# A change to a kernel

A Trainium2 kernel in Tile for eight cores. Each change is traced through the code before it is run; then its result is given, and at the end why.

## The inputs

From the reference program:

~~~python
kernel_name = 'mk_xattn_seq_d1_seqx_r2_9a43aa'
~~~

The reference program's inputs, by name, type and shape, before any split over the cores:

~~~text
x: bfloat16 [8, 512, 1024]
ctx_2048: bfloat16 [8, 512, 1024]
mask_Bx1xSxS2_ff0: bfloat16 [8, 1, 512, 512]
L0_xattn_Wq: bfloat16 [1024, 1024]
L0_xattn_bq: bfloat16 [1024]
L0_xattn_Wk: bfloat16 [1024, 256]
L0_xattn_bk: bfloat16 [256]
L0_xattn_Wv: bfloat16 [1024, 256]
L0_xattn_bv: bfloat16 [256]
L0_xattn_Wo: bfloat16 [1024, 1024]
L0_xattn_bo: bfloat16 [1024]
L0_xattn_gamma: bfloat16 [1024]
L0_xattn_beta: bfloat16 [1024]
~~~

## The kernel

This version passes the check below.

~~~python
import concourse.bass as bass
import concourse.tile as tile
from concourse import mybir
F32 = mybir.dt.float32
BF16 = mybir.dt.bfloat16
ACT = mybir.ActivationFunctionType
ALU = mybir.AluOpType
AX = mybir.AxisListType
CORES = ("core_a", "core_b", "hbm")
def input_shard_spec():
    return {
        "x": (CORES, None, None),
        "ctx_2048": (CORES, None, None),
        "mask_Bx1xSxS2_ff0": (CORES, None, None, None),
    }
def kernel(tc, ins, outs):
    nc = tc.nc
    out = outs[0]
    x = ins["x"]
    ctx = ins["ctx_2048"]
    mask = ins["mask_Bx1xSxS2_ff0"]
    Wq, bq = ins["L0_xattn_Wq"], ins["L0_xattn_bq"]
    Wk, bk = ins["L0_xattn_Wk"], ins["L0_xattn_bk"]
    Wv, bv = ins["L0_xattn_Wv"], ins["L0_xattn_bv"]
    Wo, bo = ins["L0_xattn_Wo"], ins["L0_xattn_bo"]
    gamma, beta = ins["L0_xattn_gamma"], ins["L0_xattn_beta"]
    SCALE = 1.0 / (32.0 ** 0.5)
    EPS = 1e-6
    from contextlib import ExitStack
    es = ExitStack()
    with es:
        P1 = es.enter_context(tc.sbuf_pool(name="persist", bufs=1))
        WK = es.enter_context(tc.sbuf_pool(name="work", bufs=2))
        PS_S = es.enter_context(tc.psum_pool(name="ps_s", bufs=2))
        PS_M = es.enter_context(tc.psum_pool(name="ps_m", bufs=2))
        xT = P1.tile([128, 8, 512], BF16, name="xT")
        cT = P1.tile([128, 8, 512], BF16, name="cT")
        wq = P1.tile([128, 8, 1024], BF16, name="wq")
        wqr = P1.tile([128, 8, 1024], BF16, name="wqr")
        wk = P1.tile([128, 8, 256], BF16, name="wk")
        wv = P1.tile([128, 8, 256], BF16, name="wv")
        wo = P1.tile([128, 8, 1024], BF16, name="wo")
        qT = P1.tile([128, 8, 512], BF16, name="qT")
        kT = P1.tile([128, 2, 512], BF16, name="kT")
        v1 = P1.tile([128, 4, 8, 33], BF16, name="v1")
        em = P1.tile([128, 4, 512], BF16, name="em")
        mk = P1.tile([128, 4, 512], BF16, name="mk")
        xr = P1.tile([128, 4, 1024], BF16, name="xr")
        brow = P1.tile([10, 128], BF16, name="brow")
        bqk = P1.tile([128, 10], F32, name="bqk")
        bqt, bkt = bqk[:, 0:8], bqk[:, 8:10]
        bvb = P1.tile([128, 256], BF16, name="bvb")
        bob = P1.tile([128, 1024], BF16, name="bob")
        gab = P1.tile([128, 1024], BF16, name="gab")
        beb = P1.tile([128, 1024], BF16, name="beb")
        ident = P1.tile([128, 128], BF16, name="ident")
        recip = P1.tile([128, 4, 32], F32, name="recip")
        nhalf = P1.tile([128, 1], F32, name="nhalf")
        from concourse.masks import make_identity
        make_identity(nc, ident[:])
        nc.vector.memset(nhalf[:], -0.5)
        nc.vector.memset(v1[:, :, :, 32:33], 1.0)
        nc.sync.dma_start_transpose(out=cT[:], in_=ctx[0])
        nc.scalar.dma_start(out=wk[:], in_=Wk.rearrange("(b p) n -> p b n", p=128))
        nc.sync.dma_start_transpose(out=xT[:], in_=x[0])
        nc.scalar.dma_start(out=wqr[:, :, 0:512], in_=Wq[:, 0:512].rearrange("(b p) n -> p b n", p=128))
        for a in range(2):
            nc.gpsimd.dma_start(
                out=brow[a * 4:a * 4 + 4, :].rearrange("j (g d) -> j g d", g=4),
                in_=bq[a * 512:(a + 1) * 512].rearrange("(g j d) -> j g d", g=4, j=4))
        nc.gpsimd.dma_start(out=brow[8:10, :], in_=bk.rearrange("(a r) -> a r", a=2))
        nc.scalar.dma_start(out=mk[:], in_=mask[0, 0].rearrange("(c p) s -> p c s", p=128))
        nc.scalar.dma_start(out=wv[:], in_=Wv.rearrange("(b p) n -> p b n", p=128))
        nc.scalar.dma_start(out=bvb[:], in_=bv[:].partition_broadcast(128))
        nc.scalar.dma_start(out=wqr[:, :, 512:1024], in_=Wq[:, 512:1024].rearrange("(b p) n -> p b n", p=128))
        nc.sync.dma_start(out=xr[:], in_=x[0].rearrange("(c p) n -> p c n", p=128))
        nc.sync.dma_start(out=bob[:], in_=bo[:].partition_broadcast(128))
        nc.sync.dma_start(out=wo[:], in_=Wo.rearrange("(b p) n -> p b n", p=128))
        nc.sync.dma_start(out=gab[:], in_=gamma[:].partition_broadcast(128))
        nc.sync.dma_start(out=beb[:], in_=beta[:].partition_broadcast(128))
        rmax = P1.tile([128, 4], F32, name="rmax")
        nmax = P1.tile([128, 4], F32, name="nmax")
        emn = P1.tile([128, 4, 512], BF16, name="emn")
        nc.vector.tensor_reduce(out=rmax[:], in_=mk[:], op=ALU.max, axis=AX.X)
        nc.vector.tensor_scalar(out=nmax[:], in0=rmax[:], scalar1=-1.0, scalar2=None, op0=ALU.mult)
        for lc in range(4):
            nc.scalar.activation(emn[:, lc, :], mk[:, lc, :], ACT.Exp, bias=nmax[:, lc:lc + 1], scale=1.0)
        def misc(dt=F32, n=512):
            return PS_M.tile([128, n], dt, name="misc", tag="misc")
        pb = misc(BF16, 1024)
        nc.tensor.transpose(pb[:, 0:10], brow[:], ident[0:10, 0:10])
        nc.vector.tensor_copy(out=bqk[:], in_=pb[:, 0:10])
        for hf in range(2):
            pt = misc(BF16, 1024)
            for c2 in range(2):
                for lc in range(4):
                    c = hf * 2 + c2
                    nc.tensor.transpose(pt[:, (c2 * 4 + lc) * 128:(c2 * 4 + lc + 1) * 128],
                                        emn[:, lc, c * 128:(c + 1) * 128], ident[:])
            nc.vector.tensor_copy(out=em[:, hf * 2:hf * 2 + 2, :].rearrange("p c l -> p (c l)"), in_=pt[:])
        def proj_k(a):
            ps = misc()
            for b in range(8):
                nc.tensor.matmul(ps[:], wk[:, b, a * 128:(a + 1) * 128], cT[:, b, :], start=b == 0, stop=b == 7)
            nc.vector.tensor_scalar(out=kT[:, a, :], in0=ps[:], scalar1=bkt[:, a:a + 1], scalar2=None, op0=ALU.add)
        def proj_q(a, j):
            ps = misc()
            for b in range(8):
                w = wq[:, b, a * 512 + j * 128:a * 512 + (j + 1) * 128]
                nc.tensor.matmul(ps[:], w, xT[:, b, :], start=b == 0, stop=b == 7)
            nc.vector.tensor_scalar(out=qT[:, a * 4 + j, :], in0=ps[:], scalar1=bqt[:, a * 4 + j:a * 4 + j + 1],
                                    scalar2=None, op0=ALU.add)
        def proj_v(c):
            ps = misc()
            for b in range(8):
                nc.tensor.matmul(ps[:, 0:256], cT[:, b, c * 128:(c + 1) * 128], wv[:, b, :], start=b == 0, stop=b == 7)
            nc.vector.tensor_tensor(out=v1[:, c, :, 0:32], in0=ps[:, 0:256].rearrange("p (g d) -> p g d", d=32),
                                    in1=bvb[:].rearrange("p (g d) -> p g d", d=32), op=ALU.add)
        def perm_q(a, eng):
            for b2 in range(2):
                B = slice(b2 * 4, b2 * 4 + 4)
                src = wqr[:, B, a * 512:(a + 1) * 512].rearrange("p b (g j d) -> p b g j d", g=4, j=4)
                dst = wq[:, B, a * 512:(a + 1) * 512].rearrange("p b (j g d) -> p b g j d", g=4, j=4)
                for j in range(4):
                    eng.tensor_copy(out=dst[:, :, :, j, :], in_=src[:, :, :, j, :])
        perm_q(0, nc.vector)
        perm_q(1, nc.vector)
        proj_k(0)
        for j in range(4):
            proj_q(0, j)
        for c in range(4):
            proj_v(c)
        proj_k(1)
        for j in range(4):
            proj_q(1, j)
        GROUPS = [(0, 3), (3, 6), (6, 9), (9, 12), (12, 14), (14, 16)]
        def attn_unit(lc, a, o):
            L = slice(lc * 128, (lc + 1) * 128)
            pt = WK.tile([128, 16, 512], BF16, name="pt", tag="pt")
            for (t0, t1) in GROUPS:
                sp = PS_S.tile([128, 3, 512], F32, name="sp", tag="sp")
                for t in range(t0, t1):
                    c, g = divmod(t, 4)
                    r = slice(32 * g, 32 * g + 32)
                    nc.tensor.matmul(sp[:, t - t0, :], kT[r, a, c * 128:(c + 1) * 128],
                                     qT[r, a * 4:a * 4 + 4, L], start=True, stop=True)
                nc.scalar.activation(pt[:, t0:t1, :], sp[:, 0:t1 - t0, :], ACT.Exp, scale=SCALE)
            for c in range(4):
                v = pt[:, c * 4:c * 4 + 4, :].rearrange("p g (j l) -> p (g j) l", j=4)
                e = em[:, c, L].unsqueeze(1).to_broadcast([128, 16, 128])
                eng = nc.gpsimd if c == 3 else nc.vector
                eng.tensor_tensor(out=v, in0=v, in1=e, op=ALU.mult)
            for gp in range(2):
                ps = misc()
                for hh in range(8):
                    g, j = gp * 2 + hh // 4, hh % 4
                    for c in range(4):
                        nc.tensor.matmul(ps[:, hh * 33:hh * 33 + 33],
                                         pt[:, c * 4 + g, j * 128:(j + 1) * 128], v1[:, c, a * 4 + g, :],
                                         start=c == 0, stop=c == 3)
                h0 = a * 16 + gp * 8
                pv = ps[:, 0:264].rearrange("p (h e) -> p h e", e=33)
                nc.vector.reciprocal(recip[:, lc, h0:h0 + 8], pv[:, :, 32])
                nc.vector.tensor_tensor(out=o[:, h0 * 32:(h0 + 8) * 32].rearrange("p (h d) -> p h d", d=32),
                                        in0=pv[:, :, 0:32],
                                        in1=recip[:, lc, h0:h0 + 8].unsqueeze(2).to_broadcast([128, 8, 32]),
                                        op=ALU.mult)
        def out_chunk(lc, o):
            tp = misc(BF16, 1024)
            for b in range(8):
                nc.tensor.transpose(tp[:, b * 128:(b + 1) * 128], o[:, b * 128:(b + 1) * 128], ident[:])
            oT = WK.tile([128, 8, 128], BF16, name="oT", tag="oT")
            nc.vector.tensor_copy(out=oT[:].rearrange("p b l -> p (b l)"), in_=tp[:])
            y = WK.tile([128, 1024], F32, name="y", tag="y")
            xb = WK.tile([128, 1024], F32, name="xb", tag="xb")
            nc.gpsimd.tensor_tensor(out=xb[:], in0=xr[:, lc, :], in1=bob[:], op=ALU.add)
            st = WK.tile([128, 2, 6], F32, name="st", tag="st")
            for n in range(2):
                N = slice(n * 512, (n + 1) * 512)
                ps = misc()
                for b in range(8):
                    nc.tensor.matmul(ps[:], oT[:, b, :], wo[:, b, N], start=b == 0, stop=b == 7)
                nc.vector.tensor_tensor(out=y[:, N], in0=ps[:], in1=xb[:, N], op=ALU.add)
                nc.vector.bn_stats(out=st[:, n, :], in_=y[:, N])
            mv = WK.tile([128, 2], F32, name="mv", tag="mv")
            nc.vector.bn_aggr(out=mv[:], in_=st[:].rearrange("p a b -> p (a b)"))
            ve = WK.tile([128, 1], F32, name="ve", tag="ve")
            nc.vector.tensor_scalar(out=ve[:], in0=mv[:, 1:2], scalar1=EPS, scalar2=None, op0=ALU.add)
            rs = WK.tile([128, 1], F32, name="rs", tag="rs")
            nc.gpsimd.tensor_tensor(out=rs[:], in0=ve[:], in1=nhalf[:], op=ALU.pow)
            yo = WK.tile([128, 1024], BF16, name="yo", tag="yo")
            z = yo
            nc.vector.tensor_scalar(out=z[:], in0=y[:], scalar1=mv[:, 0:1], scalar2=rs[:],
                                    op0=ALU.subtract, op1=ALU.mult)
            nc.vector.tensor_tensor(out=z[:], in0=z[:], in1=gab[:], op=ALU.mult)
            nc.vector.tensor_tensor(out=yo[:], in0=z[:], in1=beb[:], op=ALU.add)
            return yo
        for lc in range(4):
            o = WK.tile([128, 1024], BF16, name="o", tag="o")
            for a in range(2):
                attn_unit(lc, a, o)
            yo = out_chunk(lc, o)
            every = WK.tile([128, 8, 1024], BF16, name="every", tag="every")
            with tc.collective(replica_groups=[list(range(8))], shared_outs=[every[:]], sems=1) as cc:
                (recv,) = cc.sems
                inc = cc.remote_dma_broadcast_einops(every[:], yo[:], remote_sem=recv,
                                                     repeat="R p f -> S p R f")
                cc.wait_inc(recv, inc, acquire=[every[:]])
            nc.sync.dma_start(out=out[:, lc * 128:(lc + 1) * 128, :].rearrange("r p f -> p r f"),
                              in_=every[:])
~~~

## The check

Each version is built for the chip and then run in the instruction-level simulator with its race detector on. The run must end, and the outputs must be finite and agree with the reference within bounds. A version can fail by a data race, a semaphore race, a deadlock, NaN or inf, wrong values, a read of memory that it has not written, or a refusal by the build. The simulator fills memory that was never written with NaN and refuses most reads of bytes that still belong to an earlier tile. Tile gives a tile its slot at its first write; tiles of one tag take their slots in the order in which the code first writes them, while other ready work may be reordered; a deadlock over slots is found when the kernel is built. The race detector takes semaphore waits and drains, with what follows from them, as order. Queue order serves between TensorE's matmuls and transposes, except in the row-tile case below; on another engine it does not order a compute instruction's write after an earlier compute instruction's read, whatever the distance. It also counts as data races, when nothing orders them, two engines on one PSUM bank and 32-partition quadrant, reads included; two matmuls from different row tiles of one tiling mode into one bank and quadrant; and two Pool instructions in which different Q7 cores both read or both write the same 16 partitions, the cores being counted from each operand's start partition. A wait on an engine's compute instruction covers its earlier compute instructions. Most reads of SBUF or PSUM bytes last written under another tensor's name are refused, padding included.

## Change 1, to the kernel above

~~~diff
--- before.py
+++ after.py
@@ -1,11 +1,19 @@
 import concourse.bass as bass
 import concourse.tile as tile
 from concourse import mybir
+from concourse.libnrt import (
+    PhysicalAddress,
+    get_dma_mask_from_physical,
+    logical_to_physical_core_id,
+)
+from concourse.masks import make_identity
+from contextlib import ExitStack
 F32 = mybir.dt.float32
 BF16 = mybir.dt.bfloat16
 ACT = mybir.ActivationFunctionType
 ALU = mybir.AluOpType
 AX = mybir.AxisListType
+ENG = mybir.EngineType
 CORES = ("core_a", "core_b", "hbm")
 def input_shard_spec():
     return {
@@ -26,17 +34,16 @@
     gamma, beta = ins["L0_xattn_gamma"], ins["L0_xattn_beta"]
     SCALE = 1.0 / (32.0 ** 0.5)
     EPS = 1e-6
-    from contextlib import ExitStack
     es = ExitStack()
     with es:
         P1 = es.enter_context(tc.sbuf_pool(name="persist", bufs=1))
         WK = es.enter_context(tc.sbuf_pool(name="work", bufs=2))
-        PS_S = es.enter_context(tc.psum_pool(name="ps_s", bufs=2))
-        PS_M = es.enter_context(tc.psum_pool(name="ps_m", bufs=2))
+        PT = es.enter_context(tc.sbuf_pool(name="ptp", bufs=10))
+        PS_S = es.enter_context(tc.psum_pool(name="ps_s", bufs=5))
+        PS_M = es.enter_context(tc.psum_pool(name="ps_m", bufs=3))
         xT = P1.tile([128, 8, 512], BF16, name="xT")
         cT = P1.tile([128, 8, 512], BF16, name="cT")
         wq = P1.tile([128, 8, 1024], BF16, name="wq")
-        wqr = P1.tile([128, 8, 1024], BF16, name="wqr")
         wk = P1.tile([128, 8, 256], BF16, name="wk")
         wv = P1.tile([128, 8, 256], BF16, name="wv")
         wo = P1.tile([128, 8, 1024], BF16, name="wo")
@@ -44,7 +51,6 @@
         kT = P1.tile([128, 2, 512], BF16, name="kT")
         v1 = P1.tile([128, 4, 8, 33], BF16, name="v1")
         em = P1.tile([128, 4, 512], BF16, name="em")
-        mk = P1.tile([128, 4, 512], BF16, name="mk")
         xr = P1.tile([128, 4, 1024], BF16, name="xr")
         brow = P1.tile([10, 128], BF16, name="brow")
         bqk = P1.tile([128, 10], F32, name="bqk")
@@ -56,41 +62,51 @@
         ident = P1.tile([128, 128], BF16, name="ident")
         recip = P1.tile([128, 4, 32], F32, name="recip")
         nhalf = P1.tile([128, 1], F32, name="nhalf")
-        from concourse.masks import make_identity
+        rmax = P1.tile([128, 4], F32, name="rmax")
+        nmax = P1.tile([128, 4], F32, name="nmax")
+        arena = P1.tile([128, 28, 1024], BF16, name="arena")
+        wqr = arena[:, 0:8, :]
+        mk = arena[:, 8:10, :].rearrange("p a n -> p (a n)").rearrange("p (c s) -> p c s", c=4)
+        emn = arena[:, 10:12, :].rearrange("p a n -> p (a n)").rearrange("p (c s) -> p c s", c=4)
         make_identity(nc, ident[:])
         nc.vector.memset(nhalf[:], -0.5)
         nc.vector.memset(v1[:, :, :, 32:33], 1.0)
-        nc.sync.dma_start_transpose(out=cT[:], in_=ctx[0])
-        nc.scalar.dma_start(out=wk[:], in_=Wk.rearrange("(b p) n -> p b n", p=128))
-        nc.sync.dma_start_transpose(out=xT[:], in_=x[0])
-        nc.scalar.dma_start(out=wqr[:, :, 0:512], in_=Wq[:, 0:512].rearrange("(b p) n -> p b n", p=128))
+        def wview(W, c0, c1, b0=0, b1=8):
+            return W[b0 * 128:b1 * 128, c0:c1].rearrange("(b p) n -> p b n", p=128)
         for a in range(2):
             nc.gpsimd.dma_start(
                 out=brow[a * 4:a * 4 + 4, :].rearrange("j (g d) -> j g d", g=4),
                 in_=bq[a * 512:(a + 1) * 512].rearrange("(g j d) -> j g d", g=4, j=4))
         nc.gpsimd.dma_start(out=brow[8:10, :], in_=bk.rearrange("(a r) -> a r", a=2))
-        nc.scalar.dma_start(out=mk[:], in_=mask[0, 0].rearrange("(c p) s -> p c s", p=128))
-        nc.scalar.dma_start(out=wv[:], in_=Wv.rearrange("(b p) n -> p b n", p=128))
+        nc.sync.dma_start_transpose(out=cT[:, :, 0:256], in_=ctx[0, 0:256])
+        nc.scalar.dma_start(out=wk[:, :, 0:128], in_=wview(Wk, 0, 128))
+        nc.scalar.dma_start(out=wqr[:, 0:4, 0:512], in_=wview(Wq, 0, 512, 0, 4))
+        nc.scalar.dma_start(out=wqr[:, 4:8, 0:512], in_=wview(Wq, 0, 512, 4, 8))
+        nc.sync.dma_start_transpose(out=xT[:, :, 0:256], in_=x[0, 0:256])
+        nc.scalar.dma_start(out=mk, in_=mask[0, 0].rearrange("(c p) s -> p c s", p=128))
+        nc.sync.dma_start_transpose(out=cT[:, :, 256:512], in_=ctx[0, 256:512])
+        nc.scalar.dma_start(out=wv[:], in_=wview(Wv, 0, 256))
         nc.scalar.dma_start(out=bvb[:], in_=bv[:].partition_broadcast(128))
-        nc.scalar.dma_start(out=wqr[:, :, 512:1024], in_=Wq[:, 512:1024].rearrange("(b p) n -> p b n", p=128))
+        nc.scalar.dma_start(out=wk[:, :, 128:256], in_=wview(Wk, 128, 256))
+        nc.sync.dma_start(out=wqr[:, :, 512:1024], in_=wview(Wq, 512, 1024))
+        nc.sync.dma_start_transpose(out=xT[:, :, 256:512], in_=x[0, 256:512])
         nc.sync.dma_start(out=xr[:], in_=x[0].rearrange("(c p) n -> p c n", p=128))
         nc.sync.dma_start(out=bob[:], in_=bo[:].partition_broadcast(128))
-        nc.sync.dma_start(out=wo[:], in_=Wo.rearrange("(b p) n -> p b n", p=128))
+        nc.sync.dma_start(out=wo[:], in_=wview(Wo, 0, 1024))
         nc.sync.dma_start(out=gab[:], in_=gamma[:].partition_broadcast(128))
         nc.sync.dma_start(out=beb[:], in_=beta[:].partition_broadcast(128))
-        rmax = P1.tile([128, 4], F32, name="rmax")
-        nmax = P1.tile([128, 4], F32, name="nmax")
-        emn = P1.tile([128, 4, 512], BF16, name="emn")
-        nc.vector.tensor_reduce(out=rmax[:], in_=mk[:], op=ALU.max, axis=AX.X)
-        nc.vector.tensor_scalar(out=nmax[:], in0=rmax[:], scalar1=-1.0, scalar2=None, op0=ALU.mult)
-        for lc in range(4):
-            nc.scalar.activation(emn[:, lc, :], mk[:, lc, :], ACT.Exp, bias=nmax[:, lc:lc + 1], scale=1.0)
         def misc(dt=F32, n=512):
             return PS_M.tile([128, n], dt, name="misc", tag="misc")
-        pb = misc(BF16, 1024)
-        nc.tensor.transpose(pb[:, 0:10], brow[:], ident[0:10, 0:10])
-        nc.vector.tensor_copy(out=bqk[:], in_=pb[:, 0:10])
-        for hf in range(2):
+        def bias_prep():
+            pb = misc(BF16, 1024)
+            nc.tensor.transpose(pb[:, 0:10], brow[:], ident[0:10, 0:10])
+            nc.vector.tensor_copy(out=bqk[:], in_=pb[:, 0:10])
+        def mask_exp():
+            nc.vector.tensor_reduce(out=rmax[:], in_=mk, op=ALU.max, axis=AX.X)
+            nc.vector.tensor_scalar(out=nmax[:], in0=rmax[:], scalar1=-1.0, scalar2=None, op0=ALU.mult)
+            for lc in range(4):
+                nc.scalar.activation(emn[:, lc, :], mk[:, lc, :], ACT.Exp, bias=nmax[:, lc:lc + 1], scale=1.0)
+        def mask_t(hf):
             pt = misc(BF16, 1024)
             for c2 in range(2):
                 for lc in range(4):
@@ -98,90 +114,103 @@
                     nc.tensor.transpose(pt[:, (c2 * 4 + lc) * 128:(c2 * 4 + lc + 1) * 128],
                                         emn[:, lc, c * 128:(c + 1) * 128], ident[:])
             nc.vector.tensor_copy(out=em[:, hf * 2:hf * 2 + 2, :].rearrange("p c l -> p (c l)"), in_=pt[:])
-        def proj_k(a):
+        def perm_q(a, b2, eng):
+            B = slice(b2 * 4, b2 * 4 + 4)
+            src = wqr[:, B, a * 512:(a + 1) * 512].rearrange("p b (g j d) -> p b g j d", g=4, j=4)
+            dst = wq[:, B, a * 512:(a + 1) * 512].rearrange("p b (j g d) -> p b g j d", g=4, j=4)
+            for j in range(4):
+                eng.tensor_copy(out=dst[:, :, :, j, :], in_=src[:, :, :, j, :])
+        def evict_bias(dst, src, b, eng):
+            if eng == "act":
+                nc.scalar.activation(dst, src, ACT.Identity, bias=b, scale=1.0)
+            else:
+                nc.vector.tensor_scalar(out=dst, in0=src, scalar1=b, scalar2=None, op0=ALU.add)
+        def proj_k(a, h, eng="dve"):
+            H = slice(h * 256, h * 256 + 256)
             ps = misc()
             for b in range(8):
-                nc.tensor.matmul(ps[:], wk[:, b, a * 128:(a + 1) * 128], cT[:, b, :], start=b == 0, stop=b == 7)
-            nc.vector.tensor_scalar(out=kT[:, a, :], in0=ps[:], scalar1=bkt[:, a:a + 1], scalar2=None, op0=ALU.add)
-        def proj_q(a, j):
+                nc.tensor.matmul(ps[:, 0:256], wk[:, b, a * 128:(a + 1) * 128], cT[:, b, H], start=b == 0, stop=b == 7)
+            evict_bias(kT[:, a, H], ps[:, 0:256], bkt[:, a:a + 1], eng)
+        def proj_q(a, j, h, eng="dve"):
+            H = slice(h * 256, h * 256 + 256)
             ps = misc()
             for b in range(8):
-                w = wq[:, b, a * 512 + j * 128:a * 512 + (j + 1) * 128]
-                nc.tensor.matmul(ps[:], w, xT[:, b, :], start=b == 0, stop=b == 7)
-            nc.vector.tensor_scalar(out=qT[:, a * 4 + j, :], in0=ps[:], scalar1=bqt[:, a * 4 + j:a * 4 + j + 1],
-                                    scalar2=None, op0=ALU.add)
+                nc.tensor.matmul(ps[:, 0:256], wq[:, b, a * 512 + j * 128:a * 512 + (j + 1) * 128], xT[:, b, H],
+                                 start=b == 0, stop=b == 7)
+            evict_bias(qT[:, a * 4 + j, H], ps[:, 0:256], bqt[:, a * 4 + j:a * 4 + j + 1], eng)
         def proj_v(c):
             ps = misc()
             for b in range(8):
                 nc.tensor.matmul(ps[:, 0:256], cT[:, b, c * 128:(c + 1) * 128], wv[:, b, :], start=b == 0, stop=b == 7)
             nc.vector.tensor_tensor(out=v1[:, c, :, 0:32], in0=ps[:, 0:256].rearrange("p (g d) -> p g d", d=32),
                                     in1=bvb[:].rearrange("p (g d) -> p g d", d=32), op=ALU.add)
-        def perm_q(a, eng):
-            for b2 in range(2):
-                B = slice(b2 * 4, b2 * 4 + 4)
-                src = wqr[:, B, a * 512:(a + 1) * 512].rearrange("p b (g j d) -> p b g j d", g=4, j=4)
-                dst = wq[:, B, a * 512:(a + 1) * 512].rearrange("p b (j g d) -> p b g j d", g=4, j=4)
-                for j in range(4):
-                    eng.tensor_copy(out=dst[:, :, :, j, :], in_=src[:, :, :, j, :])
-        perm_q(0, nc.vector)
-        perm_q(1, nc.vector)
-        proj_k(0)
-        for j in range(4):
-            proj_q(0, j)
-        for c in range(4):
-            proj_v(c)
-        proj_k(1)
-        for j in range(4):
-            proj_q(1, j)
-        GROUPS = [(0, 3), (3, 6), (6, 9), (9, 12), (12, 14), (14, 16)]
-        def attn_unit(lc, a, o):
+        pts = {}
+        def burst(lc, a, c):
             L = slice(lc * 128, (lc + 1) * 128)
-            pt = WK.tile([128, 16, 512], BF16, name="pt", tag="pt")
-            for (t0, t1) in GROUPS:
-                sp = PS_S.tile([128, 3, 512], F32, name="sp", tag="sp")
-                for t in range(t0, t1):
-                    c, g = divmod(t, 4)
-                    r = slice(32 * g, 32 * g + 32)
-                    nc.tensor.matmul(sp[:, t - t0, :], kT[r, a, c * 128:(c + 1) * 128],
-                                     qT[r, a * 4:a * 4 + 4, L], start=True, stop=True)
-                nc.scalar.activation(pt[:, t0:t1, :], sp[:, 0:t1 - t0, :], ACT.Exp, scale=SCALE)
-            for c in range(4):
-                v = pt[:, c * 4:c * 4 + 4, :].rearrange("p g (j l) -> p (g j) l", j=4)
-                e = em[:, c, L].unsqueeze(1).to_broadcast([128, 16, 128])
-                eng = nc.gpsimd if c == 3 else nc.vector
-                eng.tensor_tensor(out=v, in0=v, in1=e, op=ALU.mult)
-            for gp in range(2):
-                ps = misc()
-                for hh in range(8):
-                    g, j = gp * 2 + hh // 4, hh % 4
-                    for c in range(4):
-                        nc.tensor.matmul(ps[:, hh * 33:hh * 33 + 33],
-                                         pt[:, c * 4 + g, j * 128:(j + 1) * 128], v1[:, c, a * 4 + g, :],
-                                         start=c == 0, stop=c == 3)
-                h0 = a * 16 + gp * 8
-                pv = ps[:, 0:264].rearrange("p (h e) -> p h e", e=33)
-                nc.vector.reciprocal(recip[:, lc, h0:h0 + 8], pv[:, :, 32])
-                nc.vector.tensor_tensor(out=o[:, h0 * 32:(h0 + 8) * 32].rearrange("p (h d) -> p h d", d=32),
-                                        in0=pv[:, :, 0:32],
-                                        in1=recip[:, lc, h0:h0 + 8].unsqueeze(2).to_broadcast([128, 8, 32]),
-                                        op=ALU.mult)
-        def out_chunk(lc, o):
+            pt = PT.tile([128, 4, 512], BF16, name="pt", tag="pt")
+            pts[lc, a, c] = pt
+            sps = []
+            for g in range(4):
+                sp = PS_S.tile([128, 512], F32, name="sp", tag="sp")
+                r = slice(32 * g, 32 * g + 32)
+                nc.tensor.matmul(sp[:], kT[r, a, c * 128:(c + 1) * 128],
+                                 qT[r, a * 4:a * 4 + 4, L], start=True, stop=True)
+                sps.append(sp)
+            for g in range(4):
+                nc.scalar.activation(pt[:, g, :], sps[g][:], ACT.Exp, scale=SCALE)
+            v = pt[:].rearrange("p g (j l) -> p (g j) l", j=4)
+            e = em[:, c, L].unsqueeze(1).to_broadcast([128, 16, 128])
+            eng = nc.gpsimd if c == 0 else nc.vector
+            eng.tensor_tensor(out=v, in0=v, in1=e, op=ALU.mult)
+        os_ = {}
+        def pv(lc, a, gp):
+            if a == 0 and gp == 0:
+                os_[lc] = WK.tile([128, 1024], BF16, name="o", tag="o")
+            o = os_[lc]
+            ps = misc()
+            for hh in range(8):
+                g, j = gp * 2 + hh // 4, hh % 4
+                for c in range(4):
+                    nc.tensor.matmul(ps[:, hh * 33:hh * 33 + 33],
+                                     pts[lc, a, c][:, g, j * 128:(j + 1) * 128], v1[:, c, a * 4 + g, :],
+                                     start=c == 0, stop=c == 3)
+            h0 = a * 16 + gp * 8
+            pvv = ps[:, 0:264].rearrange("p (h e) -> p h e", e=33)
+            nc.vector.reciprocal(recip[:, lc, h0:h0 + 8], pvv[:, :, 32])
+            nc.vector.tensor_tensor(out=o[:, h0 * 32:(h0 + 8) * 32].rearrange("p (h d) -> p h d", d=32),
+                                    in0=pvv[:, :, 0:32],
+                                    in1=recip[:, lc, h0:h0 + 8].unsqueeze(2).to_broadcast([128, 8, 32]),
+                                    op=ALU.mult)
+        oTs, ys, sts = {}, {}, {}
+        def otr(lc, a):
+            if a == 0:
+                oTs[lc] = WK.tile([128, 8, 128], BF16, name="oT", tag="oT")
             tp = misc(BF16, 1024)
-            for b in range(8):
-                nc.tensor.transpose(tp[:, b * 128:(b + 1) * 128], o[:, b * 128:(b + 1) * 128], ident[:])
-            oT = WK.tile([128, 8, 128], BF16, name="oT", tag="oT")
-            nc.vector.tensor_copy(out=oT[:].rearrange("p b l -> p (b l)"), in_=tp[:])
-            y = WK.tile([128, 1024], F32, name="y", tag="y")
-            xb = WK.tile([128, 1024], F32, name="xb", tag="xb")
-            nc.gpsimd.tensor_tensor(out=xb[:], in0=xr[:, lc, :], in1=bob[:], op=ALU.add)
-            st = WK.tile([128, 2, 6], F32, name="st", tag="st")
-            for n in range(2):
-                N = slice(n * 512, (n + 1) * 512)
-                ps = misc()
-                for b in range(8):
-                    nc.tensor.matmul(ps[:], oT[:, b, :], wo[:, b, N], start=b == 0, stop=b == 7)
-                nc.vector.tensor_tensor(out=y[:, N], in0=ps[:], in1=xb[:, N], op=ALU.add)
-                nc.vector.bn_stats(out=st[:, n, :], in_=y[:, N])
+            for b in range(4):
+                nc.tensor.transpose(tp[:, b * 128:(b + 1) * 128],
+                                    os_[lc][:, a * 512 + b * 128:a * 512 + (b + 1) * 128], ident[:])
+            nc.vector.tensor_copy(out=oTs[lc][:, a * 4:a * 4 + 4, :].rearrange("p b l -> p (b l)"), in_=tp[:, 0:512])
+        ops = {}
+        def oproj(lc, n, b0, b1):
+            N = slice(n * 512, (n + 1) * 512)
+            if b0 == 0:
+                ops[lc, n] = misc()
+            ps = ops[lc, n]
+            for b in range(b0, b1):
+                nc.tensor.matmul(ps[:], oTs[lc][:, b, :], wo[:, b, N], start=b == 0, stop=b == 7)
+            if b1 < 8:
+                return
+            if n == 0:
+                ys[lc] = WK.tile([128, 1024], BF16, name="y", tag="y")
+                sts[lc] = WK.tile([128, 2, 6], F32, name="st", tag="st")
+            y, st = ys[lc], sts[lc]
+            nc.vector.tensor_tensor(out=y[:, N], in0=ps[:], in1=xr[:, lc, N], op=ALU.add)
+            nc.vector.bn_stats(out=st[:, n, :], in_=y[:, N])
+            if n == 1:
+                finish(lc)
+        rank0 = {}
+        def finish(lc):
+            y, st = ys[lc], sts[lc]
             mv = WK.tile([128, 2], F32, name="mv", tag="mv")
             nc.vector.bn_aggr(out=mv[:], in_=st[:].rearrange("p a b -> p (a b)"))
             ve = WK.tile([128, 1], F32, name="ve", tag="ve")
@@ -189,22 +218,113 @@
             rs = WK.tile([128, 1], F32, name="rs", tag="rs")
             nc.gpsimd.tensor_tensor(out=rs[:], in0=ve[:], in1=nhalf[:], op=ALU.pow)
             yo = WK.tile([128, 1024], BF16, name="yo", tag="yo")
-            z = yo
-            nc.vector.tensor_scalar(out=z[:], in0=y[:], scalar1=mv[:, 0:1], scalar2=rs[:],
+            nc.vector.tensor_scalar(out=yo[:], in0=y[:], scalar1=mv[:, 0:1], scalar2=rs[:],
                                     op0=ALU.subtract, op1=ALU.mult)
-            nc.vector.tensor_tensor(out=z[:], in0=z[:], in1=gab[:], op=ALU.mult)
-            nc.vector.tensor_tensor(out=yo[:], in0=z[:], in1=beb[:], op=ALU.add)
-            return yo
-        for lc in range(4):
-            o = WK.tile([128, 1024], BF16, name="o", tag="o")
-            for a in range(2):
-                attn_unit(lc, a, o)
-            yo = out_chunk(lc, o)
-            every = WK.tile([128, 8, 1024], BF16, name="every", tag="every")
-            with tc.collective(replica_groups=[list(range(8))], shared_outs=[every[:]], sems=1) as cc:
-                (recv,) = cc.sems
-                inc = cc.remote_dma_broadcast_einops(every[:], yo[:], remote_sem=recv,
-                                                     repeat="R p f -> S p R f")
-                cc.wait_inc(recv, inc, acquire=[every[:]])
-            nc.sync.dma_start(out=out[:, lc * 128:(lc + 1) * 128, :].rearrange("r p f -> p r f"),
-                              in_=every[:])
+            nc.vector.tensor_tensor(out=yo[:], in0=yo[:], in1=gab[:], op=ALU.mult)
+            nc.vector.tensor_tensor(out=yo[:], in0=yo[:], in1=beb[:], op=ALU.add)
+            send(lc, yo)
+        coll = {}
+        def send(lc, yo):
+            cc = coll["cc"]
+            sem = cc.sems[lc]
+            R = slice(lc * 128, (lc + 1) * 128)
+            for arm in tc.SwitchCoreId([ENG.Pool, ENG.SP], n=256):
+                rank = arm.logical % 8
+                root = logical_to_physical_core_id(arm.logical - rank, arm.node_id_4, trn_type="TRN2")
+                if rank != 0:
+                    pa = PhysicalAddress.from_phys(root, node_id=arm.node_id_4)
+                    slot = (rank - 1) * 4 + lc
+                    cc.remote_dma(
+                        arena[:, slot, :], yo[:], remote_sem=sem, pid=pa.pnc, routing_id=pa.rid,
+                        dma_engine_mask=get_dma_mask_from_physical(arm.pa.phys, root))
+                else:
+                    inc = 0
+                    for r in range(1, 8):
+                        src = logical_to_physical_core_id(arm.logical + r, arm.node_id_4, trn_type="TRN2")
+                        inc += bin(get_dma_mask_from_physical(src, root)).count("1")
+                    av = arena[:].rearrange("p (r c) n -> p r c n", c=4)[:, :, lc, :]
+                    if lc == 0:
+                        cc.wait_entry_barrier(synchronizes=[arena[:]])
+                    nc.sync.dma_start(out=out[0, R, :], in_=yo[:])
+                    cc.wait_inc(sem, inc, acquire=[av])
+                    nc.sync.dma_start(out=out[1:8, R, :].rearrange("r p f -> p r f"), in_=av)
+        units = [(0, 0), (1, 0), (0, 1), (1, 1), (2, 0), (2, 1), (3, 0), (3, 1)]
+        bursts = [(lc, a, c) for lc, a in units for c in range(4)]
+        work = []
+        def add(cost, after, f, *args):
+            work.append((cost, after, f, args))
+        for c in range(4):
+            add(1.1, 0, proj_v, c)
+        add(1.1, 0, proj_k, 1, 0)
+        add(1.1, 0, proj_k, 1, 1)
+        for j in range(4):
+            add(1.1, 0, proj_q, 1, j, 0)
+        for gp in range(2):
+            add(0.85, 5, pv, 0, 0, gp)
+        for gp in range(2):
+            add(0.85, 9, pv, 1, 0, gp)
+        for j in range(4):
+            add(1.1, 0, proj_q, 0, j, 1)
+        for gp in range(2):
+            add(0.85, 13, pv, 0, 1, gp)
+        add(0.3, 14, otr, 0, 0)
+        for j in range(2):
+            add(1.1, 0, proj_q, 1, j, 1)
+        add(0.3, 14, otr, 0, 1)
+        for n in range(2):
+            add(2.1, 15, oproj, 0, n, 0, 8)
+        for j in range(2, 4):
+            add(1.1, 0, proj_q, 1, j, 1)
+        for gp in range(2):
+            add(0.85, 17, pv, 1, 1, gp)
+        add(0.3, 18, otr, 1, 0)
+        for gp in range(2):
+            add(0.85, 21, pv, 2, 0, gp)
+        add(0.3, 18, otr, 1, 1)
+        for n in range(2):
+            add(2.1, 19, oproj, 1, n, 0, 8)
+        for gp in range(2):
+            add(0.85, 25, pv, 2, 1, gp)
+        add(0.3, 25, otr, 2, 0)
+        add(0.3, 26, otr, 2, 1)
+        for n in range(2):
+            add(2.1, 26, oproj, 2, n, 0, 8)
+        for gp in range(2):
+            add(0.85, 29, pv, 3, 0, gp)
+        add(0.3, 30, otr, 3, 0)
+        for n in range(2):
+            add(1.05, 30, oproj, 3, n, 0, 4)
+        for gp in range(2):
+            add(0.85, 32, pv, 3, 1, gp)
+        add(0.3, 32, otr, 3, 1)
+        for n in range(2):
+            add(1.05, 32, oproj, 3, n, 4, 8)
+        with tc.manual_schedule(engines={ENG.PE}):
+            for b2 in range(2):
+                perm_q(0, b2, nc.vector)
+            bias_prep()
+            proj_k(0, 0)
+            mask_exp()
+            for j in range(4):
+                proj_q(0, j, 0, "act" if j % 2 else "dve")
+            proj_k(0, 1)
+            burst(*bursts[0])
+            mask_t(0)
+            mask_t(1)
+            for b2 in range(2):
+                perm_q(1, b2, nc.vector)
+            for lc in range(4):
+                nc.gpsimd.tensor_tensor(out=xr[:, lc, :], in0=xr[:, lc, :], in1=bob[:], op=ALU.add)
+            coll["cc"] = es.enter_context(
+                tc.collective(replica_groups=[list(range(8))], shared_outs=[arena[:]], sems=4))
+            total = sum(w[0] for w in work)
+            done, wi = 0.0, 0
+            for k in range(1, 33):
+                target = total * k / 32.0
+                while wi < len(work) and (k == 32 or (done < target and work[wi][1] <= k - 1)):
+                    cost, after, f, args = work[wi]
+                    f(*args)
+                    done += cost
+                    wi += 1
+                if k < 32:
+                    burst(*bursts[k])
~~~

### Trace

1. The diff, hunk by hunk.
 - Imports: core-id helpers and `ENG` are added.
 - Pools: `PT` with 10 slots; `PS_S` goes from 2 slots of three banks to 5 of one; `PS_M` from 2 to 3.
 - Persistent tiles: `wqr`, `mk` and `emn` become views of a new `arena` [128, 28, 1024].
 - Loads: split by halves; some change queue.
 - `bias_prep`, `mask_exp`, `mask_t(hf)`: inline code becomes functions.
 - `proj_k`, `proj_q`: 256-column halves, optionally evicted on ScalarE.
 - `attn_unit` splits into `burst` (scores, exp, mask product) and `pv`.
 - `out_chunk` splits into `otr`, `oproj`, `finish`; `y` becomes bf16; `xb` becomes an in-place update of `xr`.
 - The all-gather becomes sends to rank 0, with four semaphores.
 - A cost-driven work list interleaves items with 32 bursts, with PE order manual.

2. PSUM space: 5 + 3 = 8 one-bank slots (`misc(BF16, 1024)` is 2048 bytes), exactly the eight banks. It fits.

3. SBUF space. Without the arena, persistent tiles sum to 89,740 bytes: xT, cT, qT and xr 4 × 8192; wq and wo 2 × 16384; wk, wv and em 3 × 4096; kT 2048; v1 2112; bob, gab and beb 3 × 2048; bvb 512; recip 512; ident and brow 256 each; 76 of small ones. The arena adds 57,344, `pt` 10 × 4096 = 40,960, and `work` about 2 × (4 × 2048 + 64) = 16,512. The total is 204,556 before small padding, against about 212,992. It fits by about 8 KiB.

4. Do the 10 `pt` slots close a cycle with the manual PE order? Burst k needs all pts of unit u read before k = 4u + 10. The costs sum to 52.6, so each k adds 1.64.
 - k = 1: done reaches 2.2 (two `proj_v`).
 - k = 7 and 8: both `pv(0,0)` are emitted, ahead of burst 10.
 - k = 10: `pv(1,0)` runs, ahead of burst 14.
 - k = 14: `pv(0,1)`, ahead of burst 18. k = 19: `pv(1,1)`, ahead of 22. k = 22: `pv(2,0)`, ahead of 26. k = 26: `pv(2,1)`, ahead of 30.
 - k = 32: everything left, `pv(3,1)` included, after burst 31.
 No cycle is found.

5. Are projections emitted before the bursts that read them? Burst 8 (unit (0,1)) needs `proj_k(1,*)` and `proj_q(1,j,0)`, finished at k = 7. Burst 16 (unit (2,0)) needs `proj_q(0,j,1)`, finished at k = 11. Burst 20 (unit (2,1)) needs `proj_q(1,j,1)`, finished at k = 18. These reads follow their writes.

6. Misc slots at the end: `oproj(3,n,0,4)` keeps two slots open while `pv(3,1,gp)` and `otr(3,1)` run. The third slot serves those in turn, as slots come from a free pool. The groups lie in separate banks, so the Trainium skill's PSUM page, by which a `first_mm` clears its whole bank, does no harm here.

7. Row tiles: the four K=32 score matmuls of a burst go to four `sp` tiles in four banks. Reuse of a bank waits for the exp that read it, which itself waited for the earlier matmul. No PSUM conflict follows.

8. The mask path: who writes `em` before the first mask product? The only writer is in `mask_t`: `nc.vector.tensor_copy(out=em[:, hf * 2:hf * 2 + 2, :]...`. The reader is in `burst`: `e = em[:, c, L].unsqueeze(1).to_broadcast([128, 16, 128])`, followed at once by `eng.tensor_tensor(out=v, in0=v, in1=e, op=ALU.mult)`. The preamble emits, in order:
 `mask_exp()`, the `proj_q` loop, `proj_k(0, 1)`, `burst(*bursts[0])`, `mask_t(0)`, `mask_t(1)`.
 `bursts[0]` is (0, 0, 0), so c = 0 and L = 0:128. The product goes to `nc.gpsimd` and reads `em[:, 0, 0:128]`.

9. Could something earlier have filled those bytes? `mask_exp` writes only `rmax`, `nmax` and `emn`, and `emn` is an arena view, not `em`. No memset touches `em`. Is the product deferred? No: `burst` issues it directly, with no queue or callback; the work list holds no mask step.

10. Could scheduling move the copy ahead of the read? Dependencies are recorded in traced order. The product is traced first, so the later copy into `em[:, 0:2, :]` is a write after that read and must wait for it. The manual block pins only PE, but reordering elsewhere cannot turn a recorded WAR into a RAW. Burst 0 therefore reads bytes that nothing has written, on every schedule. `em` also has no slot until its first write, so the builder may object to the read itself; either way the fault is a read before any write. In the former code both transposes and the copies to `em` preceded the first `attn_unit`.

11. Later bursts: burst 1 and on are emitted after both `mask_t` calls, so only the product of burst 0 is affected. Left to run, NaN would go into `pt` of (0, 0, 0) and through `pv(0, 0, gp)` into the first 128 rows.

12. Arena aliasing: `tc.collective(... shared_outs=[arena[:]], sems=4)` is entered after `perm_q(1, ...)` and `mask_t(1)`, so the last local readers of the views are traced before it. `slot = (rank - 1) * 4 + lc` runs from 0 to 27 and matches `"p (r c) n -> p r c n"` with c=4. Each chunk has its own semaphore, and `inc` sums the engines of seven senders. How a sender takes the entry barrier inside `remote_dma` is not printed, so it is left open. Only rank 0 writes `out`; whether the check reads other cores' copies is likewise not printed.

13. `xr` is updated on Pool before any `oproj` reads it, and `y` in bf16 costs only one more rounding. `o`, `oT`, `y` and `yo` with two slots each rotate in time: `os_[2]` is first written at k = 22, after `otr(0,1)` at k = 15.

14. Weighing: the slot and bank changes close. The certain fault is the mask product of burst 0, traced before `em` has any writer. It is met early, before any output is sent, so an unwritten read is forecast. NaN in an output, or a build-time complaint about the slot, are lesser ways in which the same fault might be reported.

Verdict before the run: it reads memory that it has not written, or goes out of bounds (chance of passing: 4 in 100).

### Result

The version read memory that it had not written, or went out of bounds.

~~~text
concourse.bass_interp.WorkerFailure: Worker process crashed during simulation: 1 (exit code 1), 2 (exit code 1), 3 (exit code 1), 4 (exit code 1), 5 (exit code 1), 6 (exit code 1), 7 (exit code 1), 8 (exit code 1)
Worker 1 raised RuntimeError: Attempt to read data for sbuf tensor em_118 (id: 15) accessed memory that's uninitialized
(The other workers' errors are in this exception's `raised`, and on stderr.)
~~~

## Why change 1 failed

Another version passed the same check. Against the failing version:

~~~diff
--- before.py
+++ after.py
@@ -308,9 +308,9 @@
             for j in range(4):
                 proj_q(0, j, 0, "act" if j % 2 else "dve")
             proj_k(0, 1)
-            burst(*bursts[0])
             mask_t(0)
             mask_t(1)
+            burst(*bursts[0])
             for b2 in range(2):
                 perm_q(1, b2, nc.vector)
             for lc in range(4):
~~~

The message names `em` as read while uninitialized. In the failing version `em` is written only by the `nc.vector.tensor_copy(out=em[:, hf * 2:hf * 2 + 2, :]...` inside `mask_t`. The preamble traces `burst(*bursts[0])` before `mask_t(0)` and `mask_t(1)`. `bursts[0]` is (0, 0, 0), so the burst issues at once, on `nc.gpsimd`, a `tensor_tensor` with `in1=e`, a view of `em[:, 0, 0:128]`. No traced write precedes that read. Dependencies follow traced order, so the later copy into `em[:, 0:2, :]` is a write after that read and must wait for it; the read meets unwritten bytes on every schedule.

In the passing kernel both transposes and the copies into `em` stand before the first `attn_unit`, which protected the same product.

The repair moves `burst(*bursts[0])` below both `mask_t` calls. The product then has a real read-after-write dependency on the copy, so this is a cure. The rule comes from the code order and the message.

A chip would be harmed: the exponentials of the first key chunk for rows 0 to 127, heads 0 to 15, would be multiplied by whatever SBUF held before the mask arrived. No chip run is shown.

The trace in hindsight. Steps 8 to 10 decided it: the sole writer of `em` is traced after the first reader, and tracing order turns the copy into a write after read. The message confirms the tensor. Step 10's aside that the builder "may object to the read itself" is settled: the build went through and the simulator objected at the read. Step 3's recount gives 89,740 and 204,556 again. The repaired version's pass settles, for the simulator, the doubts about `pt` slots, `misc` slots, SBUF space and the arena views, and the barrier left open in step 12.

To carry over. When inline preparation is turned into functions and one consumer is hoisted to start early, list each tile that the consumer reads and check that its writer is called above it in traced order, because Tile will not move a later write ahead of an earlier read.
